# A change to a kernel

A Trainium2 kernel in raw Bass. Each change is traced through the code before it is run; then its result is given, and at the end why.

## The inputs

The reference program's inputs, by name, type and shape:

~~~text
L0_attn_x: float32 [1, 4096, 512]
L0_attn_w_qkv: float32 [1536, 512]
L0_attn_w_out: float32 [512, 512]
L0_attn_w_c1: float32 [128, 512]
L0_attn_w_c2: float32 [1, 128]
L0_ffn_w_gate: int8 [512, 2048]
L0_ffn_w_up: int8 [512, 2048]
L0_ffn_w_down: int8 [2048, 512]
L0_ffn_s_gate: float32 [2048]
L0_ffn_s_up: float32 [2048]
L0_ffn_s_down: float32 [512]
~~~

## The kernel

This version passes the check below. Parts that the changes do not touch are left out, as marked.

~~~python
from contextlib import ExitStack
import concourse.bass as bass
from concourse import mybir
F32 = mybir.dt.float32
F16 = mybir.dt.float16
BF16 = mybir.dt.bfloat16
I32 = mybir.dt.int32
ALU = mybir.AluOpType
ACT = mybir.ActivationFunctionType
AX = mybir.AxisListType
P = 128
EMB = 512
HEADS = 16
HEAD_DIM = EMB // HEADS
HALF = HEAD_DIM // 2
WINDOW = 64
INTER = 2048
EPS = 1e-5
SCALE = float(HEAD_DIM) ** -0.5
KC = EMB // P
TILE = 512
NB = TILE // P
HG = 4
NG = HEADS // HG
STEPS = NB * NG
X1_SCALE = 2.0 ** 10
MASKED = -(2.0 ** 120)
EXPONENT_BITS = 0x7F800000
SPLIT_FROM = 2
SEARCHED = (2, 3, 3)
SEARCH_FROM = 10
TURN_AT = 6
assert STEPS == INTER // P and WINDOW * 2 == P
def done(kind, instruction):
    instruction.then_inc(kind[0], 1)
def wait(kind, eng, tile, n):
    sem, per_tile = kind
    value = tile * per_tile + (n + 1)
    if isinstance(value, int) and value <= 0:
        return
    eng.wait_ge(sem, value)
def free_view(ap, dims, offset=0):
    return bass.AP(ap.tensor, ap.offset + offset, [list(ap.ap[0])] + [list(d) for d in dims])
def build(nc, x, xT, w_qkvT, w_outT, w_gate, w_up, w_down, s_gate, s_up, s_down, rope, mask_mid, mask_first,
# ... lines 45 to 47 left out
    S = x.shape[0]
    NT = S // TILE
    ctx = ExitStack()
    with ctx:
        def sb(name, shape, dt):
            return ctx.enter_context(nc.sbuf_tensor(name, shape, dt))
        def sem(name):
            return ctx.enter_context(nc.semaphore(name))
        wqkv = sb("wqkv", [P, KC, 3 * EMB], F32)
        wout = sb("wout", [P, KC, EMB], F32)
# ... lines 58 to 60 left out
        eye32 = sb("eye32", [P, P], F32)
# ... lines 62 to 75 left out
        half_power = sb("half_power", [P, 1], F32)
        xT_sb = sb("xT_sb", [P, 2, KC, P], F32)
        tables = sb("tables", [P, NB, 4, HALF], F32)
        qkT = sb("qkT", [P, 2 * NB + 1, HEADS, P], F16)
        v_own = sb("v_own", [P, NB, EMB], F32)
        v_cross = sb("v_cross", [P, NB + 1, EMB], F32)
        probs = sb("probs", [P, HG, P], F32)
        probsT = sb("probsT", [P, HG, P], F32)
        oT = sb("oT", [P, 2, KC, P], F32)
        x1 = sb("x1", [P, NB, EMB], F32)
        x1T = sb("x1T", [P, 2, KC, TILE], F16)
        fuse = sb("fuse", [P, STEPS, 2, TILE], F16)
        ffn_tmp = sb("ffn_tmp", [P, 2, TILE], F32)
        y = sb("y", [P, 2, EMB], F32)
        row_max = sb("row_max", [P, 2, HG], F32)
        neg_max = sb("neg_max", [P, 2, HG], F32)
        row_sum = sb("row_sum", [P, 2, HEADS], F32)
        inv_sum = sb("inv_sum", [P, HEADS], F32)
        stats = sb("stats", [P, 2, 6], F32)
        mean_var = sb("mean_var", [P, 2, 4], F32)
        rstd = sb("rstd", [P, 2], F32)
        x_rows = x1T[:, :, :, :].rearrange("p a k t -> p (a k t)").bitcast(F32).rearrange("p (b n) -> p b n", b=NB)
        fuse32 = fuse[:, :, :, :].rearrange("p s a t -> p (s a t)").bitcast(F32)
        ROPE_AT, SPLIT_AT = 8, 12
        rope_t = [fuse32[:, (ROPE_AT + i) * EMB:(ROPE_AT + i + 1) * EMB] for i in range(4)]
        split_at = SPLIT_AT * 2 * TILE
        qk_split = fuse[:, :, :, :].rearrange("p s a t -> p (s a t)")[:, split_at:split_at + 2 * HEADS * P]\
            .rearrange("p (z h r d) -> p z h r d", z=2, h=HEADS, r=4)
        x1_split = qkT[:, 2:4, :, :].rearrange("p s h c -> p (s h c)").rearrange("p (b z n) -> p b z n", b=NB, z=2)
        bank = [ctx.enter_context(nc.psum_tensor(f"bank{i}", [P, 512], F32)) for i in range(8)]
        bank32 = [b[:, :] for b in bank]
        bank16 = [b[:, :].bitcast(F16) for b in bank]
        S_BANK, PT_BANK, T_BANK, O_BANK = 4, 5, 6, 7
        TURN_BANKS = (PT_BANK, T_BANK, O_BANK, PT_BANK)
        def ev(name, per_tile):
            return sem(name), per_tile
        v_done = ev("v_done", NB)
        qk_done = ev("qk_done", NB)
        x1_turned = ev("x1_turned", NB)
        qk_turned = ev("qk_turned", STEPS)
        scores_done = ev("scores_done", STEPS)
        probs_turned = ev("probs_turned", STEPS)
        pv_done = ev("pv_done", STEPS)
        gate_done = ev("gate_done", STEPS)
        up_done = ev("up_done", STEPS)
        o_turned = ev("o_turned", NB)
        down_done = ev("down_done", NB)
        proj_done = ev("proj_done", NB)
        v_kept = ev("v_kept", NB)
        x1T_kept = ev("x1T_kept", NB)
        qk_high = ev("qk_high", 4 * NB)
        fuse_high = ev("fuse_high", STEPS)
        qkT_kept_s = ev("qkT_kept_s", 2 * (NB - 1))
        exp_done = ev("exp_done", 2 * STEPS)
        tanh_done = ev("tanh_done", STEPS)
        probsT_kept = ev("probsT_kept", STEPS)
        oT_kept = ev("oT_kept", NB)
        x1_high = ev("x1_high", NB)
        k_carried = ev("k_carried", 1)
        tables_scaled = ev("tables_scaled", 1)
        rope_read = ev("rope_read", NB)
        rope_done = ev("rope_done", NB)
        qk_low = ev("qk_low", NB)
        qkT_kept_v = ev("qkT_kept_v", 2 * (NB - 1) + NG)
        max_done = ev("max_done", STEPS)
        bias_done = ev("bias_done", STEPS)
        gated = ev("gated", STEPS)
        fused = ev("fused", STEPS)
        fuse_low = ev("fuse_low", STEPS)
        sum_inverted = ev("sum_inverted", NB)
        o_kept = ev("o_kept", NB)
        down_read = ev("down_read", NB)
        ln2_chain = ev("ln2_chain", 5 * NB)
        y_ready = ev("y_ready", NB)
        proj_read = ev("proj_read", NB)
        ln1_chain = ev("ln1_chain", 4 * NB)
        x1_ready = ev("x1_ready", NB)
# ... lines 153 to 162 left out
        SETUP_MAXIMA, SETUP_ALL = 5, 24
# ... lines 164 to 167 left out
        PART = NB * EMB
# ... lines 169 to 173 left out
        HALVES = 2 * (NT - 1)
# ... lines 175 to 177 left out
        def tile_rows(a):
            return x[bass.ds(a * TILE, TILE), :].rearrange("(b p) n -> p b n", p=P)
        def wait_qkT(eng, a, j, m):
            if j == NB - 1:
                wait(qkT_kept_v, eng, a, 2 * j + m)
            else:
                wait(qkT_kept_s if m % 2 else qkT_kept_v, eng, a, 2 * j + m // 2)
        def turned_qk(j, m):
            b = T_BANK if j == NB - 1 else TURN_BANKS[m]
            q_slot, k_slot = j, 2 * NB - 1 - j
            dst = free_view(qkT[:, q_slot, HG * m, :], [[(k_slot - q_slot) * HEADS * P, 2], [1, HG * P]])
            return dst, bank16[b].rearrange("p (z c) -> p z c", z=2)
        def probs_place(s, ffn):
            return probs[:, :, :] if ffn or s % 2 == 0 else ffn_tmp[:, 1, :].rearrange("p (h c) -> p h c", h=HG)
        def pt_bank(s, ffn):
            return PT_BANK if ffn or s % 2 == 0 else 1
        def probsT_place(s, ffn):
            return probsT[:, :, :] if ffn or s % 2 == 0 else ffn_tmp[:, 0, :].rearrange("p (h c) -> p h c", h=HG)
        def proj_bank(j, ffn):
            return 2 + j % 2 if ffn or j < 2 else j - 2
        def x1_bank(j, attn):
            return O_BANK if attn else (O_BANK, T_BANK, S_BANK, PT_BANK)[j]
        def score_bank(s, ffn):
            return S_BANK if ffn or s % 2 == 0 else 0
        def bodies(eng, body):
            body(0, True, False)
            with eng.Fori(1, NT) as t:
                body(t, True, True)
            body(NT, False, True)
        block = ctx.enter_context(nc.Block())
        @block.sync
        def _(sp):
            def load_xT(a, j):
                wait(qk_done, sp, a, j - 2)
                src = xT.rearrange("(k p) s -> p k s", p=P)[:, :, bass.ds(a * TILE + j * P, P)]
                sp.dma_start(xT_sb[:, j % 2, :, :], src).then_inc(xT_in[j % 2], 16)
            def load_wqkv(part):
                cols = slice(part * EMB, (part + 1) * EMB)
                sp.dma_start(wqkv[:, :, cols], w_qkvT.rearrange("(k p) n -> p k n", p=P)[:, :, cols])\
                    .then_inc(wqkv_in[part], 16)
            def load_stage(which):
                for i in which:
                    dst = stage[i].rearrange("p (b n) -> p b n", b=NB)
                    sp.dma_start(dst, tile_rows(i + 1)).then_inc(stage_in[i], 16)
            load_wqkv(2)
            def body(t, attn, ffn):
                if not attn:
                    return
                a = t
                load_xT(a, 0)
                if not ffn:
                    for src, dst in ((s_gate, s_raw[:, 0:STEPS]), (s_up, s_raw[:, STEPS:2 * STEPS]),
                                     (mask_first, raw_const[:, 2 * P:3 * P])):
                        sp.dma_start(dst, src).then_inc(const_in, 16)
                    sp.dma_start(x_rows, tile_rows(0)).then_inc(rows_in, 16)
                    load_wqkv(0)
                    load_wqkv(1)
                load_xT(a, 1)
                if ffn:
                    wait(rope_read, sp, a - 1, NB - 1)
                src = rope[bass.ds(a * TILE, TILE), :].rearrange("(b p) c -> p b c", p=P)
                sp.dma_start(tables[:, :, :, :].rearrange("p b c i -> p b (c i)"), src).then_inc(tables_in, 16)
                if not ffn:
                    load_stage(range(0, 3))
                load_xT(a, 2)
                if not ffn:
                    load_stage(range(3, 5))
                load_xT(a, 3)
                if ffn:
                    wait(up_done, sp, t - 1, STEPS - 1)
                    sp.dma_start(x_rows, tile_rows(a)).then_inc(rows_in, 16)
                else:
                    load_stage(range(5, NT - 1))
                    sp.dma_start(wout[:, :, :], w_outT.rearrange("(k p) n -> p k n", p=P)).then_inc(wout_in, 16)
                    sp.dma_start(sdown[:, :], s_down.to_broadcast([P, EMB])).then_inc(sdown_in, 16)
            bodies(sp, body)
        @block.gpsimd
        def _(pool):
# ... lines 256 to 268 left out
            def body(t, attn, ffn):
                for j in range(NB):
                    if ffn:
                        wait(ln2_chain, pool, t - 1, 5 * j + 4)
                        done(rstd2, pool.tensor_tensor(rstd[:, 1:2], mean_var[:, 1, 1:2], half_power[:, :], ALU.pow))
                    if attn:
                        wait(ln1_chain, pool, t, 4 * j + 3)
                        done(rstd1, pool.tensor_tensor(rstd[:, 0:1], mean_var[:, 0, 1:2], half_power[:, :], ALU.pow))
                    if ffn:
                        wait(y_ready, pool, t - 1, j)
                        dst = out[bass.ds((t - 1) * TILE + j * P, P), :]
                        pool.dma_start(dst, y[:, j % 2, :]).then_inc(y_moved[j % 2], 16)
            bodies(pool, body)
            for i in range(2):
                pool.wait_ge(y_moved[i], 16 * (1 + NT * NB // 2))
        @block.tensor
        def _(pe):
            def product(dst, pairs):
                for i, (lhsT, rhs) in enumerate(pairs):
                    last = pe.matmul(dst, lhsT, rhs, start=(i == 0), stop=(i == len(pairs) - 1))
                return last
            def qkv(j, part, dst):
                cols = slice(part * EMB, (part + 1) * EMB)
                return product(dst, [(xT_sb[:, j % 2, k, :], wqkv[:, k, cols]) for k in range(KC)])
            def turn_qk(a, j, m, ffn):
                b = T_BANK if j == NB - 1 else TURN_BANKS[m]
                if m == 0:
                    wait(qk_low, pe, a, j)
                if j == NB - 1:
                    wait_qkT(pe, a, *((j, m - 1) if m else (j - 1, 1)))
                elif m == 3:
                    wait_qkT(pe, a, j, 0)
                elif m == 2 and ffn:
                    wait(x1T_kept, pe, a - 1, j + 1)
                elif j:
                    wait_qkT(pe, a, j - 1, 3 if m == 0 else m)
                elif m < 2:
                    wait(oT_kept, pe, a - 1, NB - 1)
                for z in range(2):
                    for h in range(HG):
                        src = qk_split[:, z, HG * m + h, :, :].rearrange("p r d -> p (r d)")
                        last = pe.transpose(bank16[b][:, (z * HG + h) * P:(z * HG + h + 1) * P], src, eye16[:, :])
                done(qk_turned, last)
            def scores(t, a, s, ffn):
                b, g = s // NG, s % NG
                dst = bank32[score_bank(s, ffn)]
                wait_qkT(pe, a, b, g)
                if s == 0:
                    wait(k_carried, pe, a, 0)
                    wait(v_kept, pe, a, NB - 1)
                elif ffn:
                    wait(exp_done, pe, a, 2 * s - 1)
                elif s == 1:
                    wait(rope_read, pe, a, NB - 2)
                else:
                    wait(exp_done, pe, a, 2 * s - 3)
                for h in range(HG):
                    head = HG * g + h
# ... lines 327 to 333 left out
            def turn_probs(a, s, ffn):
                if s == 0:
                    wait_qkT(pe, a, NB - 2, 3)
                elif ffn:
                    wait(probsT_kept, pe, a, s - 1)
                elif s == 1:
                    wait(rope_read, pe, a, NB - 2)
                else:
                    wait(probsT_kept, pe, a, s - 2)
                for h in range(HG):
                    if h % 2 == 0:
                        wait(exp_done, pe, a, 2 * s + h // 2)
                    last = pe.transpose(bank32[pt_bank(s, ffn)][:, h * P:(h + 1) * P], probs_place(s, ffn)[:, h, :],
                                        eye32[:, :])
                done(probs_turned, last)
            def weigh_v(a, s, ffn):
                b, g = s // NG, s % NG
                wait(probsT_kept, pe, a, s)
                if g == 0 and b > 0:
                    wait(o_kept, pe, a, b - 1)
                if s == 0:
                    wait_qkT(pe, a, NB - 2, 2)
                for h in range(HG):
                    cols = slice((HG * g + h) * HEAD_DIM, (HG * g + h + 1) * HEAD_DIM)
                    for half, v in ((0, v_cross), (1, v_own)):
                        rows = slice(half * WINDOW, (half + 1) * WINDOW)
                        last = pe.matmul(bank32[O_BANK][rows, cols], probsT_place(s, ffn)[:, h, rows], v[:, b, cols],
                                         start=True, stop=True)
                done(pv_done, last)
            def inner(w, s, dst, rows=slice(0, TILE)):
                cols = slice(s * P, (s + 1) * P)
                return product(dst[:, rows], [(w[:, k, cols], x1T[:, z, k, rows]) for k in range(KC) for z in range(2)])
            def turn_o(a, j):
                wait(o_kept, pe, a, j)
                if j == 0:
                    wait(probsT_kept, pe, a, STEPS - 1)
                elif j == 1:
                    wait_qkT(pe, a, NB - 1, NG - 1)
                else:
                    wait(oT_kept, pe, a, j - 2)
                for k in range(KC):
                    last = pe.transpose(bank32[PT_BANK + j % 2][:, k * P:(k + 1) * P],
                                        v_own[:, j, k * P:(k + 1) * P], eye32[:, :])
                done(o_turned, last)
            def body(t, attn, ffn):
                a, f = t, t - 1
                for j in range(NB):
                    if attn:
                        pe.wait_ge(xT_in[j % 2], (a * (NB // 2) + (j // 2 + 1)) * 16)
                        if j == 0:
                            wait(exp_done, pe, a - 1, 2 * STEPS - 1)
                        else:
                            wait(v_kept, pe, a, j - 1)
                        if j == 0 and not ffn:
                            pe.wait_ge(wqkv_in[2], 16)
                        done(v_done, qkv(j, 2, bank32[S_BANK]))
                    if ffn:
                        wait(x1_low, pe, f, j)
                        if j == 0:
                            wait(o_kept, pe, f, NB - 1)
                        elif attn and j == 1:
                            wait(x1T_kept, pe, f, 0)
                        elif attn:
                            wait_qkT(pe, a, j - 2, 2)
                        for z in range(2):
                            for k in range(KC):
                                c = (z * KC + k) * P
                                last = pe.transpose(bank16[x1_bank(j, attn)][:, c:c + P],
                                                    x1_split[:, j, z, k * P:(k + 1) * P], eye16[:, :])
                        done(x1_turned, last)
                    if attn:
                        if j < 2:
# ... lines 406 to 420 left out
                for s in range(STEPS):
# ... lines 422 to 446 left out
                    if attn:
                        turn_probs(a, s, ffn)
                        if s and not ffn:
                            weigh_v(a, s - 1, ffn)
                    if attn and TURN_AT <= s < TURN_AT + NG:
                        turn_qk(a, NB - 1, s - TURN_AT, ffn)
                if attn:
                    weigh_v(a, STEPS - 1, ffn)
                if attn:
                    turn_o(a, 0)
                for j in range(NB):
                    if attn and j + 1 < NB:
                        turn_o(a, j + 1)
                    if ffn:
                        if j < 2:
                            wait(fuse_low, pe, f, STEPS - 2)
                        else:
                            wait(down_read, pe, f, j - 2)
                        rows = slice(j * P, (j + 1) * P)
                        for s in range(STEPS):
                            if j == 0 and s == STEPS - 1:
                                wait(fuse_low, pe, f, STEPS - 1)
                            for z in range(2):
                                last = pe.matmul(bank32[j % 2], fuse[:, s, z, rows], wd[:, s, :],
                                                 start=(s == 0 and z == 0), stop=(s == STEPS - 1 and z == 1))
                        done(down_done, last)
                    if attn:
                        if j == 0 and not ffn:
                            pe.wait_ge(wout_in, 16)
                        wait(oT_kept, pe, a, j)
                        if not ffn:
                            wait(*((rope_read, pe, a, NB - 1) if j < 2 else (exp_done, pe, a, 2 * STEPS - 1) if j == 2
                                   else (probsT_kept, pe, a, STEPS - 1)))
                        elif j < 2:
                            wait(fused, pe, f, STEPS - 1)
                        else:
                            wait(proj_read, pe, a, j - 2)
                        done(proj_done, product(bank32[proj_bank(j, ffn)],
                                                 [(oT[:, j % 2, k, :], wout[:, k, :]) for k in range(KC)]))
            body(0, True, False)
            pe.wait_ge(wffn_in, 3 * 16)
            with pe.Fori(1, NT) as t:
                body(t, True, True)
            body(NT, False, True)
        @block.scalar
        def _(act):
            def copy(dst, src, scale=1.0):
                return act.activation(dst, src, ACT.Copy, scale=scale)
            def keep_fuse_high(f, s):
                wait(fused, act, f, s)
                done(fuse_high, copy(fuse[:, s, 0, :], ffn_tmp[:, s % 2, :]))
            def keep_oT(a, j):
                wait(o_turned, act, a, j)
                wait(proj_done, act, a, j - 2)
                done(oT_kept, copy(oT[:, j % 2, :, :].rearrange("p k c -> p (k c)"), bank32[PT_BANK + j % 2]))
            def gate_tanh(f, s):
                wait(gate_done, act, f, s)
                if s >= 2:
                    wait(fuse_low, act, f, s - 2)
                done(tanh_done, act.activation(ffn_tmp[:, s % 2, :], bank32[2 * (s % 2)], ACT.Tanh,
                                                scale=tanh_scale[:, s:s + 1]))
            def split_high(a, j, parts=range(4)):
                wait(rope_done, act, a, j)
                wait(qk_turned, act, a, NG * j - 1)
                for i in parts:
                    z, odd = i // 2, i % 2
                    src = free_view(rope_t[2 * odd], [[HALF, HEADS], [0, 2], [1, HALF]], z * EMB // 2)
                    twice = slice(0, 2) if z == 0 else slice(0, 4, 2)
                    done(qk_high, copy(qk_split[:, z, :, twice, odd * HALF:(odd + 1) * HALF], src))
            def body(t, attn, ffn):
                a, f = t, t - 1
                for j in range(NB):
                    if attn:
                        if ffn:
                            wait(o_turned, act, a - 1, j)
                        if j == 0 and ffn:
                            wait(v_kept, act, a - 1, NB - 1)
                            copy(v_cross[WINDOW:P, 0, :], v_cross[WINDOW:P, NB, :])
                        wait(v_done, act, a, j)
                        copy(v_own[:, j, :], bank32[S_BANK])
                        copy(v_cross[0:WINDOW, j, :], bank32[S_BANK][0:WINDOW, :])
                        done(v_kept, copy(v_cross[WINDOW:P, j + 1, :], bank32[S_BANK][WINDOW:P, :]))
                    if ffn:
                        wait(x1_turned, act, f, j)
                        if j == 0:
                            wait(proj_read, act, f, NB - 1)
                        done(x1T_kept, copy(x1T[:, :, :, j * P:(j + 1) * P],
                                             bank16[x1_bank(j, attn)].rearrange("p (z k c) -> p z k c", z=2, k=KC)))
                    if attn:
                        if j:
                            for m in (1, 3):
                                wait(qk_turned, act, a, NG * (j - 1) + m)
                                done(qkT_kept_s, copy(*turned_qk(j - 1, m)))
                        if j < NB - 1:
                            split_high(a, j)
                for s in range(STEPS):
                    b, g = s // NG, s % NG
                    if ffn and s:
                        keep_fuse_high(f, s - 1)
                    if ffn and s:
                        gate_tanh(f, s)
                    if attn:
                        wait(bias_done, act, a, s)
                        wait(probs_turned, act, a, s - 1 if ffn else s - 2)
                        if g == 0:
                            wait(o_kept, act, a, b - 2)
                        for h in range(HG):
                            src = bank32[score_bank(s, ffn)][:, h * P:(h + 1) * P]
                            last = act.activation(probs_place(s, ffn)[:, h, :], src, ACT.Exp,
                                                  bias=neg_max[:, s % 2, h:h + 1], scale=qk_scale[:, int(ffn), 2:3],
                                                  accum_out=row_sum[:, b % 2, HG * g + h:HG * g + h + 1])
                            if h % 2:
                                done(exp_done, last)
                    if ffn and not s:
                        gate_tanh(f, s)
                    if attn and ffn:
                        wait(probs_turned, act, a, s)
                        wait(pv_done, act, a, s - 1)
                        done(probsT_kept, copy(probsT[:, :, :].rearrange("p h c -> p (h c)"), bank32[PT_BANK]))
                    if attn:
                        if 0 <= s - (SPLIT_FROM - 1) < 4:
                            split_high(a, NB - 1, [s - (SPLIT_FROM - 1)])
                if ffn:
                    keep_fuse_high(f, STEPS - 1)
                if attn:
                    keep_oT(a, 0)
                    for j in range(NB):
                        for ahead in (j + 1,) if ffn else ((1, 2, 3), (), (), ())[j]:
                            if ahead < NB:
                                keep_oT(a, ahead)
                        wait(x1_ready, act, a, j)
                        done(x1_high, copy(x1_split[:, j, 0, :], x1[:, j, :], X1_SCALE))
            act.wait_ge(consts_ready, 1)
            bodies(act, body)
        @block.vector
        def _(dve):
            def keep_qkT(a, j, m):
                wait(qk_turned, dve, a, NG * j + m)
                done(qkT_kept_v, dve.tensor_copy(*turned_qk(j, m)))
            def rope_products(a, j):
                even, odd = bank32[2 * (j % 2)], bank32[2 * (j % 2) + 1]
                heads = [[HALF, 2 * HEADS], [1, HALF]]
                def table(i):
                    return free_view(tables[:, j, i, :], [[0, 2 * HEADS], [1, HALF]])
                wait(qk_done, dve, a, j)
                wait(qk_high, dve, a, 4 * j - 1)
                for i, src in enumerate((even, odd, odd, even)):
                    last = dve.tensor_tensor(free_view(rope_t[i], heads), free_view(src, heads), table(i), ALU.mult)
                done(rope_read, last)
            def rope_sums(a, j):
                wait(rope_read, dve, a, j)
                dve.tensor_tensor(rope_t[0], rope_t[0], rope_t[1], ALU.subtract)
                done(rope_done, dve.tensor_tensor(rope_t[2], rope_t[2], rope_t[3], ALU.add))
            def split_low(a, j, parts=range(4)):
                for i in parts:
                    z, odd = i // 2, i % 2
                    wait(qk_high, dve, a, 4 * j + i)
                    part = slice(odd * HALF, (odd + 1) * HALF)
                    src = free_view(rope_t[2 * odd], [[HALF, HEADS], [0, 2], [1, HALF]], z * EMB // 2)
                    high = free_view(qk_split[:, z, 0, 0, part], [[P, HEADS], [0, 2], [1, HALF]])
                    twice = slice(2, 4) if z == 0 else slice(1, 4, 2)
                    last = dve.tensor_tensor(qk_split[:, z, :, twice, part], src, high, ALU.subtract)
                if parts[-1] == 3:
                    done(qk_low, last)
            def keep_probsT(a, s):
                wait(probs_turned, dve, a, s)
                wait(pv_done, dve, a, s - 2)
                done(probsT_kept, dve.tensor_copy(probsT_place(s, False).rearrange("p h c -> p (h c)"),
                                                   bank32[pt_bank(s, False)]))
            def search(i):
                dve.wait_ge(stage_in[i // 2], 16)
                half = stage[i // 2][:, i % 2 * PART // 2:(i % 2 + 1) * PART // 2]
                dve.tensor_reduce(half_max[:, i + 1:i + 2], half, AX.X, ALU.max,
                                  apply_absolute_value=True).then_inc(halves_searched, 1)
            def normalise_o(a, b):
                wait(pv_done, dve, a, NG * (b + 1) - 1)
                done(sum_inverted, dve.reciprocal(inv_sum[:, :], row_sum[:, b % 2, :]))
                wait(sum_inverted, dve, a, b)
                view = [[HEAD_DIM, HEADS], [1, HEAD_DIM]]
                done(o_kept, dve.tensor_tensor(free_view(v_own[:, b, :], view), free_view(bank32[O_BANK], view),
                                                free_view(inv_sum[:, :], [[1, HEADS], [0, HEAD_DIM]]), ALU.mult))
            def keep_fuse_low(f, s):
                wait(fuse_high, dve, f, s)
                done(fuse_low, dve.tensor_tensor(fuse[:, s, 1, :], ffn_tmp[:, s % 2, :], fuse[:, s, 0, :],
                                                  ALU.subtract))
            def add_x(a, j, ffn):
                wait(proj_done, dve, a, j)
                done(proj_read, dve.tensor_tensor(x1[:, j, :], bank32[proj_bank(j, ffn)], x_rows[:, j, :], ALU.add))
            def moments(chain, tile, first, rows, z):
                st, mv = stats[:, z, :], mean_var[:, z, :]
                done(chain, dve.bn_stats(st, rows))
                wait(chain, dve, tile, first)
                dve.tensor_tensor(mv[:, 0:2], st[:, 1:3], st[:, 4:6], ALU.add)
# ... lines 640 to 647 left out
            def body(t, attn, ffn):
                a, f = t, t - 1
                if attn:
                    before = qkT[:, 2 * NB, :, WINDOW:P]
                    if ffn:
                        wait_qkT(dve, a - 1, NB - 1, NG - 1)
                        dve.wait_ge(setup, SETUP_ALL)
                        done(k_carried, dve.tensor_copy(before, qkT[:, NB, :, WINDOW:P]))
# ... lines 656 to 672 left out
                for s in range(STEPS):
                    if attn:
# ... lines 675 to 677 left out
                        for h in range(HG):
                            unit = bank32[score_bank(s, ffn)][:, h * P:(h + 1) * P]
                            last = dve.tensor_tensor_reduce(out=unit, in0=unit, in1=mask[:, :], scale=1.0, scalar=MASKED,
                                                            op0=ALU.add, op1=ALU.max,
                                                            accum_out=row_max[:, s % 2, h:h + 1])
                        done(max_done, last)
                        wait(max_done, dve, a, s)
                        done(bias_done, dve.tensor_scalar(neg_max[:, s % 2, :], row_max[:, s % 2, :],
                                                           qk_scale[:, int(ffn), 3:4], None, ALU.mult))
                        if s == 0:
                            rope_products(a, NB - 1)
                        if s == 1:
                            rope_sums(a, NB - 1)
                    if ffn and s:
                        keep_fuse_low(f, s - 1)
                    if attn and s >= NG and s % NG == (0 if ffn else 1):
                        normalise_o(a, s // NG - 1)
                    if attn and not ffn and s:
                        keep_probsT(a, s - 1)
                    if attn and TURN_AT < s <= TURN_AT + NG:
                        keep_qkT(a, NB - 1, s - TURN_AT - 1)
                    if attn and not ffn and 0 <= s - SEARCH_FROM < HALVES - sum(SEARCHED):
                        search(sum(SEARCHED) + s - SEARCH_FROM)
                    if ffn:
                        tmp = ffn_tmp[:, s % 2, :]
                        wait(tanh_done, dve, f, s)
                        done(gated, dve.scalar_tensor_tensor(out=tmp, in0=tmp, scalar=1.0, in1=bank32[2 * (s % 2)],
                                                              op0=ALU.add, op1=ALU.mult))
                        wait(up_done, dve, f, s)
                        wait(gated, dve, f, s)
                        done(fused, dve.scalar_tensor_tensor(out=tmp, in0=bank32[2 * (s % 2) + 1],
                                                              scalar=fuse_scale[:, s:s + 1], in1=tmp,
                                                              op0=ALU.mult, op1=ALU.mult))
                    if attn and 0 <= s - SPLIT_FROM < 4:
                        split_low(a, NB - 1, [s - SPLIT_FROM])
                if attn and not ffn:
                    dve.wait_ge(halves_searched, HALVES)
                    dve.tensor_reduce(largest[:, 3:4], half_max[:, :], AX.X, ALU.max).then_inc(halves_searched, 1)
                    keep_probsT(a, STEPS - 1)
                if attn:
                    normalise_o(a, NB - 1)
                    if not ffn:
                        setup_others()
                if ffn:
                    keep_fuse_low(f, STEPS - 1)
                for j in range(NB):
                    rows_y, rows_x1 = y[:, j % 2, :], x1[:, j, :]
                    if ffn:
                        wait(down_done, dve, f, j)
                        dve.wait_ge(y_moved[j % 2], (f * (NB // 2) + (j // 2 + 1)) * 16)
                        done(down_read, dve.tensor_tensor(rows_y, bank32[j % 2], sdown[:, :], ALU.mult))
                        wait(down_read, dve, f, j)
                        done(ln2_chain, dve.tensor_tensor(rows_y, rows_y, rows_x1, ALU.add))
# ... lines 731 to 755 left out
            def chained(instruction):
                count[0] += 1
                instruction.then_inc(setup, 1)
                dve.wait_ge(setup, count[0])
            def to_powers(big):
                chained(dve.tensor_scalar(big, big, 1e-12, None, ALU.max))
                chained(dve.tensor_scalar(big.bitcast(I32), big.bitcast(I32), EXPONENT_BITS, None, ALU.bitwise_and))
            def scores_scales(z):
                place = [qk_scale[:, z, i:i + 1] for i in range(4)]
                chained(dve.tensor_tensor(place[0], power[:, 3 * z:3 * z + 1], power[:, 1:2], ALU.mult))
                chained(dve.tensor_scalar(place[0], place[0], 0.125, None, ALU.mult))
                chained(dve.reciprocal(place[1], place[0]))
                chained(dve.tensor_scalar(place[2], place[0], place[0], SCALE, ALU.mult, ALU.mult))
                chained(dve.tensor_scalar(place[3], place[2], -1.0, None, ALU.mult))
            def setup_others():
                dve.wait_ge(pool_setup, 3)
                to_powers(power[:, 3:4])
                scores_scales(1)
                chained(dve.tensor_scalar(carry_scale[:, :], qk_scale[:, 0, 0:1], qk_scale[:, 1, 1:2], None, ALU.mult))
                wait_qkT(dve, 0, NB - 1, NG - 1)
                wait(pv_done, dve, 0, STEPS - 1)
                last_k = qkT[:, NB, :, WINDOW:P]
                chained(dve.tensor_scalar(last_k, last_k, carry_scale[:, :], None, ALU.mult))
                chained(dve.reciprocal(fuse_inv[:, :], power[:, 2:3]))
                chained(dve.tensor_scalar(fuse_scale[:, :], fuse_scale[:, :], fuse_inv[:, :],
                                          0.5 * 2.0 ** -18 / X1_SCALE ** 2, ALU.mult, ALU.mult))
                dve.wait_ge(sdown_in, 16)
                chained(dve.tensor_scalar(sdown[:, :], sdown[:, :], power[:, 2:3], 2.0 ** 18, ALU.mult, ALU.mult))
                assert count[0] == SETUP_ALL
# ... lines 785 to 796 left out
            dve.tensor_reduce(largest[:, 2:3], fuse_scale[:, :], AX.X, ALU.max,
                              apply_absolute_value=True).then_inc(setup, 1)
            dve.wait_ge(rows_in, 16)
            dve.tensor_reduce(half_max[:, 0:1], x_rows, AX.XY, ALU.max, apply_absolute_value=True).then_inc(setup, 1)
            for part in range(2):
                dve.wait_ge(wqkv_in[part], 16)
                dve.tensor_reduce(part_max[:, part:part + 1], wqkv[:, :, part * EMB:(part + 1) * EMB], AX.XY, ALU.max,
                                  apply_absolute_value=True).then_inc(setup, 1)
            dve.wait_ge(setup, 4)
            dve.tensor_copy(largest[:, 0:1], half_max[:, 0:1])
# ... lines 807 to 811 left out
_OUT = (1, 4096, 512)
def kernel(L0_attn_x, L0_attn_w_qkv, L0_attn_w_out, L0_attn_w_c1, L0_attn_w_c2, L0_ffn_w_gate, L0_ffn_w_up,
# ... lines 814 to 831 left out
    earlier = np.where(key > row, 0.0, MASKED)
    nothing = np.full((WINDOW, WINDOW), MASKED)
# ... lines 834 to 852 left out
    args = [nc.dram_tensor(n, a.shape, mybir.dt.from_np(a.dtype), kind="ExternalInput").ap()
            for n, a in arrays.items()]
    out = nc.dram_tensor("out", (n_rows, EMB), F32, kind="ExternalOutput").ap()
# ... lines 856 to 859 left out
~~~

## The check

Each version is built for the chip and then run in the instruction-level simulator with its race detector on. The run must end, and the outputs must be finite and agree with the reference within bounds. A version can fail by a data race, a semaphore race, a deadlock, NaN or inf, wrong values, a read of memory that it has not written, or a refusal by the build. The simulator fills memory that was never written with NaN and refuses most reads of bytes that still belong to an earlier tile.

## Change 1, to the kernel above

~~~diff
--- before.py
+++ after.py
@@ -81,7 +81,8 @@
         v_cross = sb("v_cross", [P, NB + 1, EMB], F32)
         probs = sb("probs", [P, HG, P], F32)
         probsT = sb("probsT", [P, HG, P], F32)
-        oT = sb("oT", [P, 2, KC, P], F32)
+        row_sum = sb("row_sum", [P, 2, HG], F32)
+        inv_sum = sb("inv_sum", [P, 2, HG], F32)
         x1 = sb("x1", [P, NB, EMB], F32)
         x1T = sb("x1T", [P, 2, KC, TILE], F16)
         fuse = sb("fuse", [P, STEPS, 2, TILE], F16)
@@ -89,8 +90,6 @@
         y = sb("y", [P, 2, EMB], F32)
         row_max = sb("row_max", [P, 2, HG], F32)
         neg_max = sb("neg_max", [P, 2, HG], F32)
-        row_sum = sb("row_sum", [P, 2, HEADS], F32)
-        inv_sum = sb("inv_sum", [P, HEADS], F32)
         stats = sb("stats", [P, 2, 6], F32)
         mean_var = sb("mean_var", [P, 2, 4], F32)
         rstd = sb("rstd", [P, 2], F32)
@@ -118,7 +117,6 @@
         pv_done = ev("pv_done", STEPS)
         gate_done = ev("gate_done", STEPS)
         up_done = ev("up_done", STEPS)
-        o_turned = ev("o_turned", NB)
         down_done = ev("down_done", NB)
         proj_done = ev("proj_done", NB)
         v_kept = ev("v_kept", NB)
@@ -129,8 +127,8 @@
         exp_done = ev("exp_done", 2 * STEPS)
         tanh_done = ev("tanh_done", STEPS)
         probsT_kept = ev("probsT_kept", STEPS)
-        oT_kept = ev("oT_kept", NB)
         x1_high = ev("x1_high", NB)
+        o_kept = ev("o_kept", NB)
         k_carried = ev("k_carried", 1)
         tables_scaled = ev("tables_scaled", 1)
         rope_read = ev("rope_read", NB)
@@ -142,8 +140,8 @@
         gated = ev("gated", STEPS)
         fused = ev("fused", STEPS)
         fuse_low = ev("fuse_low", STEPS)
-        sum_inverted = ev("sum_inverted", NB)
-        o_kept = ev("o_kept", NB)
+        sum_inverted = ev("sum_inverted", 2 * STEPS)
+        probs_ready = ev("probs_ready", 2 * STEPS)
         down_read = ev("down_read", NB)
         ln2_chain = ev("ln2_chain", 5 * NB)
         y_ready = ev("y_ready", NB)
@@ -302,8 +300,10 @@
                     wait(x1T_kept, pe, a - 1, j + 1)
                 elif j:
                     wait_qkT(pe, a, j - 1, 3 if m == 0 else m)
-                elif m < 2:
-                    wait(oT_kept, pe, a - 1, NB - 1)
+                elif m == 0:
+                    wait(probsT_kept, pe, a - 1, STEPS - 1)
+                elif m == 1:
+                    wait_qkT(pe, a - 1, NB - 1, NG - 1)
                 for z in range(2):
                     for h in range(HG):
                         src = qk_split[:, z, HG * m + h, :, :].rearrange("p r d -> p (r d)")
@@ -342,39 +342,28 @@
                     wait(probsT_kept, pe, a, s - 2)
                 for h in range(HG):
                     if h % 2 == 0:
-                        wait(exp_done, pe, a, 2 * s + h // 2)
+                        wait(probs_ready, pe, a, 2 * s + h // 2)
                     last = pe.transpose(bank32[pt_bank(s, ffn)][:, h * P:(h + 1) * P], probs_place(s, ffn)[:, h, :],
                                         eye32[:, :])
                 done(probs_turned, last)
             def weigh_v(a, s, ffn):
                 b, g = s // NG, s % NG
                 wait(probsT_kept, pe, a, s)
-                if g == 0 and b > 0:
-                    wait(o_kept, pe, a, b - 1)
                 if s == 0:
                     wait_qkT(pe, a, NB - 2, 2)
-                for h in range(HG):
-                    cols = slice((HG * g + h) * HEAD_DIM, (HG * g + h + 1) * HEAD_DIM)
-                    for half, v in ((0, v_cross), (1, v_own)):
+                elif g == 0:
+                    wait(o_kept, pe, a, b - 1)
+                dst = bank32[O_BANK][:, g * P:(g + 1) * P]
+                for half, v in ((0, v_cross), (1, v_own)):
+                    for h in range(HG):
                         rows = slice(half * WINDOW, (half + 1) * WINDOW)
-                        last = pe.matmul(bank32[O_BANK][rows, cols], probsT_place(s, ffn)[:, h, rows], v[:, b, cols],
-                                         start=True, stop=True)
+                        cols = slice((HG * g + h) * HEAD_DIM, (HG * g + h + 1) * HEAD_DIM)
+                        last = pe.matmul(dst[h * HEAD_DIM:(h + 1) * HEAD_DIM, rows], v[:, b, cols],
+                                         probsT_place(s, ffn)[:, h, rows], start=True, stop=True)
                 done(pv_done, last)
             def inner(w, s, dst, rows=slice(0, TILE)):
                 cols = slice(s * P, (s + 1) * P)
                 return product(dst[:, rows], [(w[:, k, cols], x1T[:, z, k, rows]) for k in range(KC) for z in range(2)])
-            def turn_o(a, j):
-                wait(o_kept, pe, a, j)
-                if j == 0:
-                    wait(probsT_kept, pe, a, STEPS - 1)
-                elif j == 1:
-                    wait_qkT(pe, a, NB - 1, NG - 1)
-                else:
-                    wait(oT_kept, pe, a, j - 2)
-                for k in range(KC):
-                    last = pe.transpose(bank32[PT_BANK + j % 2][:, k * P:(k + 1) * P],
-                                        v_own[:, j, k * P:(k + 1) * P], eye32[:, :])
-                done(o_turned, last)
             def body(t, attn, ffn):
                 a, f = t, t - 1
                 for j in range(NB):
@@ -452,11 +441,7 @@
                         turn_qk(a, NB - 1, s - TURN_AT, ffn)
                 if attn:
                     weigh_v(a, STEPS - 1, ffn)
-                if attn:
-                    turn_o(a, 0)
                 for j in range(NB):
-                    if attn and j + 1 < NB:
-                        turn_o(a, j + 1)
                     if ffn:
                         if j < 2:
                             wait(fuse_low, pe, f, STEPS - 2)
@@ -473,7 +458,7 @@
                     if attn:
                         if j == 0 and not ffn:
                             pe.wait_ge(wout_in, 16)
-                        wait(oT_kept, pe, a, j)
+                        wait(o_kept, pe, a, j)
                         if not ffn:
                             wait(*((rope_read, pe, a, NB - 1) if j < 2 else (exp_done, pe, a, 2 * STEPS - 1) if j == 2
                                    else (probsT_kept, pe, a, STEPS - 1)))
@@ -482,7 +467,7 @@
                         else:
                             wait(proj_read, pe, a, j - 2)
                         done(proj_done, product(bank32[proj_bank(j, ffn)],
-                                                 [(oT[:, j % 2, k, :], wout[:, k, :]) for k in range(KC)]))
+                                                 [(v_own[:, j, k * P:(k + 1) * P], wout[:, k, :]) for k in range(KC)]))
             body(0, True, False)
             pe.wait_ge(wffn_in, 3 * 16)
             with pe.Fori(1, NT) as t:
@@ -495,10 +480,9 @@
             def keep_fuse_high(f, s):
                 wait(fused, act, f, s)
                 done(fuse_high, copy(fuse[:, s, 0, :], ffn_tmp[:, s % 2, :]))
-            def keep_oT(a, j):
-                wait(o_turned, act, a, j)
-                wait(proj_done, act, a, j - 2)
-                done(oT_kept, copy(oT[:, j % 2, :, :].rearrange("p k c -> p (k c)"), bank32[PT_BANK + j % 2]))
+            def keep_o(a, b):
+                wait(pv_done, act, a, NG * (b + 1) - 1)
+                done(o_kept, copy(v_own[:, b, :], bank32[O_BANK]))
             def gate_tanh(f, s):
                 wait(gate_done, act, f, s)
                 if s >= 2:
@@ -518,7 +502,7 @@
                 for j in range(NB):
                     if attn:
                         if ffn:
-                            wait(o_turned, act, a - 1, j)
+                            wait(proj_done, act, a - 1, j)
                         if j == 0 and ffn:
                             wait(v_kept, act, a - 1, NB - 1)
                             copy(v_cross[WINDOW:P, 0, :], v_cross[WINDOW:P, NB, :])
@@ -540,25 +524,26 @@
                         if j < NB - 1:
                             split_high(a, j)
                 for s in range(STEPS):
-                    b, g = s // NG, s % NG
                     if ffn and s:
                         keep_fuse_high(f, s - 1)
                     if ffn and s:
                         gate_tanh(f, s)
+                    if attn and not ffn and s > NG and s % NG == 1:
+                        keep_o(a, s // NG - 1)
                     if attn:
                         wait(bias_done, act, a, s)
                         wait(probs_turned, act, a, s - 1 if ffn else s - 2)
-                        if g == 0:
-                            wait(o_kept, act, a, b - 2)
                         for h in range(HG):
                             src = bank32[score_bank(s, ffn)][:, h * P:(h + 1) * P]
                             last = act.activation(probs_place(s, ffn)[:, h, :], src, ACT.Exp,
                                                   bias=neg_max[:, s % 2, h:h + 1], scale=qk_scale[:, int(ffn), 2:3],
-                                                  accum_out=row_sum[:, b % 2, HG * g + h:HG * g + h + 1])
+                                                  accum_out=row_sum[:, s % 2, h:h + 1])
                             if h % 2:
                                 done(exp_done, last)
                     if ffn and not s:
                         gate_tanh(f, s)
+                    if attn and ffn and s and s % NG == 0:
+                        keep_o(a, s // NG - 1)
                     if attn and ffn:
                         wait(probs_turned, act, a, s)
                         wait(pv_done, act, a, s - 1)
@@ -566,14 +551,12 @@
                     if attn:
                         if 0 <= s - (SPLIT_FROM - 1) < 4:
                             split_high(a, NB - 1, [s - (SPLIT_FROM - 1)])
+                if attn:
+                    keep_o(a, NB - 1)
                 if ffn:
                     keep_fuse_high(f, STEPS - 1)
                 if attn:
-                    keep_oT(a, 0)
                     for j in range(NB):
-                        for ahead in (j + 1,) if ffn else ((1, 2, 3), (), (), ())[j]:
-                            if ahead < NB:
-                                keep_oT(a, ahead)
                         wait(x1_ready, act, a, j)
                         done(x1_high, copy(x1_split[:, j, 0, :], x1[:, j, :], X1_SCALE))
             act.wait_ge(consts_ready, 1)
@@ -618,13 +601,15 @@
                 half = stage[i // 2][:, i % 2 * PART // 2:(i % 2 + 1) * PART // 2]
                 dve.tensor_reduce(half_max[:, i + 1:i + 2], half, AX.X, ALU.max,
                                   apply_absolute_value=True).then_inc(halves_searched, 1)
-            def normalise_o(a, b):
-                wait(pv_done, dve, a, NG * (b + 1) - 1)
-                done(sum_inverted, dve.reciprocal(inv_sum[:, :], row_sum[:, b % 2, :]))
-                wait(sum_inverted, dve, a, b)
-                view = [[HEAD_DIM, HEADS], [1, HEAD_DIM]]
-                done(o_kept, dve.tensor_tensor(free_view(v_own[:, b, :], view), free_view(bank32[O_BANK], view),
-                                                free_view(inv_sum[:, :], [[1, HEADS], [0, HEAD_DIM]]), ALU.mult))
+            def weights(a, s, ffn, half):
+                n = 2 * s + half
+                two = slice(2 * half, 2 * half + 2)
+                wait(exp_done, dve, a, n)
+                done(sum_inverted, dve.reciprocal(inv_sum[:, s % 2, two], row_sum[:, s % 2, two]))
+                wait(sum_inverted, dve, a, n)
+                place = probs_place(s, ffn)[:, two, :]
+                done(probs_ready, dve.tensor_tensor(place, place, free_view(inv_sum[:, s % 2, two], [[1, 2], [0, P]]),
+                                                     ALU.mult))
             def keep_fuse_low(f, s):
                 wait(fuse_high, dve, f, s)
                 done(fuse_low, dve.tensor_tensor(fuse[:, s, 1, :], ffn_tmp[:, s % 2, :], fuse[:, s, 0, :],
@@ -690,10 +675,11 @@
                             rope_sums(a, NB - 1)
                     if ffn and s:
                         keep_fuse_low(f, s - 1)
-                    if attn and s >= NG and s % NG == (0 if ffn else 1):
-                        normalise_o(a, s // NG - 1)
                     if attn and not ffn and s:
                         keep_probsT(a, s - 1)
+                    if attn:
+                        weights(a, s, ffn, 0)
+                        weights(a, s, ffn, 1)
                     if attn and TURN_AT < s <= TURN_AT + NG:
                         keep_qkT(a, NB - 1, s - TURN_AT - 1)
                     if attn and not ffn and 0 <= s - SEARCH_FROM < HALVES - sum(SEARCHED):
@@ -714,10 +700,8 @@
                     dve.wait_ge(halves_searched, HALVES)
                     dve.tensor_reduce(largest[:, 3:4], half_max[:, :], AX.X, ALU.max).then_inc(halves_searched, 1)
                     keep_probsT(a, STEPS - 1)
-                if attn:
-                    normalise_o(a, NB - 1)
-                    if not ffn:
-                        setup_others()
+                if attn and not ffn:
+                    setup_others()
                 if ffn:
                     keep_fuse_low(f, STEPS - 1)
                 for j in range(NB):
~~~

### Trace

1. Hunks in order.
   - SBUF: `oT` goes (2·4·128·4 = 4096 B). `row_sum` and `inv_sum` become `[P, 2, HG]`.
   - Semaphores: `o_turned` and `oT_kept` go. `probs_ready` arrives (32 per tile), `sum_inverted` becomes 32 per tile, and `o_kept` moves to the scalar engine.
   - `turn_qk`: new waits for j = 0, m = 0 and 1.
   - `turn_probs` waits on `probs_ready`.
   - `weigh_v` swaps its operands and writes O_BANK transposed.
   - `turn_o` and its calls go. The projection reads `v_own` after `o_kept`.
   - Scalar: `keep_oT` becomes `keep_o`, the `v_own` reload waits `proj_done`, and the exps accumulate by `s % 2`.
   - Vector: `normalise_o` becomes `weights`, twice per step.

2. Shapes in `weigh_v`. The stationary `v[:, b, cols]` is [128 keys, 32]. The moving `probsT_place(s, ffn)[:, h, rows]` is [128 keys, 64]. The output is [32, 64] at `dst[h*32:(h+1)*32, rows]`. Start partitions are 0, 32, 64, 96, which the Trainium skill's TensorE page names as the legal column tiles. All rows of the array are used, so no two row tiles share the bank. For s = 5, g = 1, channel h·32+d of chunk 1 lands at partition h·32+d, columns 128 to 255. That is what `lhsT = v_own[:, j, k*P:(k+1)*P]` needs for `wout[:, k, :]`: [channel, query]. Four g values times four h times two halves fill all 128 × 512 words before `keep_o`.

3. Does `start=True` on the second half damage the first? The skill's PSUM page says `first_mm` clears bits over bank × quadrant, not data. Each region gets one matmul and no accumulation, so cleared bits hurt nothing.

4. Normalising. The row sum belongs to a query, and in `probs` a query is a partition, so scaling `probs` before the transpose is right. For s = 3, half 1: n = 7, `two` = 2:4, and the view `[[1, 2], [0, P]]` of `inv_sum[:, 1, 2:4]` matches `place` [128, 2, 128]. On odd s in tile 0 `place` lies in `ffn_tmp[:, 1, :]`, with equal shape. The reciprocal waits `exp_done` n, and the multiply waits `sum_inverted` n. Both inputs are SBUF with all partitions starting at 0.

5. Can an exp overwrite `row_sum` or `probs` too early? Exp(s) in a full tile waits `probs_turned` s-1. That transpose waited `probs_ready` 2(s-1)+1, which follows the multiply, whose own wait followed the reciprocal. Tile 0 waits `probs_turned` s-2, and both buffers alternate there. At tile 1, s = 0 the wait is for the previous tile's step 15. `inv_sum[s%2]` is rewritten two steps later on the same FIFO engine, and by then exp(s+2) has waited on a transpose that waited for the multiply. Closed.

6. O_BANK and `v_own`. `keep_o(a, b)` waits `pv_done` 4b+3, so all readers of `v_own[:, b, :]` and writers of the bank are finished. The next writer, `weigh_v` at s = 4, 8, 12, waits `o_kept` b-1. At s = 0 it waits for the qk copy out of O_BANK. The next tile's x1 transposes wait `o_kept` f, 3. Counts: tile 0 issues `keep_o` at s = 5, 9, 13 and after the loop; full tiles at 4, 8, 12 and after. Four each, equal to NB.

7. Reload of `v_own[:, j, :]`: `wait(proj_done, act, a - 1, j)` follows the projection that reads it. The `v_cross` copies at j = 0 rest on `proj_done` 0, and TensorE completes matmuls in program order, so every `weigh_v` is past.

8. Banks once guarded by `oT_kept`. PT_BANK at j = 0, m = 0: after a full tile its last reader is the copy for `probsT_kept` 15, now waited; after tile 0, whose odd steps use bank 1, it is the copy for 14, which the same wait covers. T_BANK at m = 1: its last reader is `keep_qkT(3, 3)`, waited through `wait_qkT(..., NB - 1, NG - 1)`. In tile 0 the values are -16+16 = 0 and -10+6+3+1 = 0, so both return. m = 3 waits `wait_qkT(pe, a, j, 0)`. In the closing body x1 transposes use T, S and PT; `scores` at s = 15 waited qkT (3, 3), `turn_probs` 15 waited exps through `probs_ready`, and `weigh_v` 15 waited `probsT_kept` 15.

9. Deadlock in tile 0? Step 4: vector runs bias(4), `keep_probsT(3)`, then `weights(4)`, which needs exp(4). Exp(4) needs bias(4) and `probs_turned` 2. PE then turns probs 4 and weighs 3. At s = 5 scalar runs `keep_o(0)` before exp(5); it needs `pv_done` 3, already reachable. PE `weigh_v(4)` at step 5 needs `o_kept` 0, issued before exp(5). `keep_probsT(4)` at vector step 5 needs `probs_turned` 4 and `pv_done` 2. No cycle.

10. Deadlock in a full tile? Vector step s waits exp(s) before `gated` s. Exp(s) needs `gate_tanh(s)`, that is `gate_done` s and `fuse_low` s-2, and `probs_turned` s-1; all come earlier. At s = 0 exp precedes `gate_tanh`. At s = 4 `keep_o(0)` needs `pv_done` 3, which the following probsT copy waits on anyway. `turn_qk(3, 0)` at PE step 6 needs `qk_low` from vector step 5. `keep_qkT(3, 0)` at vector step 7 follows `weights(7)`, and the PE's `turn_qk(3, 1)` comes after `turn_probs(7)`. PE lines 422 to 446 are unseen, but a block there would have to wait on `gated` or `fused` of the same step to close a cycle, and nothing printed suggests it.

11. Tile 0's loans of `ffn_tmp`: tile 1's tanh writes slots 0 and 1. Scalar's last `keep_o` waited `pv_done` 15, after both the probs transpose and the probsT reads. `setup_others` keeps its own `pv_done` 15 wait after losing `normalise_o` in front.

12. Left-out lines might still name `oT` or the old sums (`stage` is defined there); nothing printed does. Semaphores fall by one net, and SBUF shrinks.

13. Weighing: no fault found. The riskiest new access is the overwrite of `v_own[:, b, :]` with O transposed while tokens of V are still wanted; `wait(pv_done, act, a, NG * (b + 1) - 1)` closes it before, and `wait(proj_done, act, a - 1, j)` after. The remaining risk is in the unseen PE step lines. The forecast is a pass.

Verdict before the run: it passes the check (chance of passing: 88 in 100).

### Result

The version passed the check.

## Why change 1 passed

A near version failed with a data race:

~~~text
PsumBankConflict: PSUM bank conflict (core 0): PE WRITE(bank7) and the earlier Activation READ(bank7) both use PSUM bank 7, partitions 0-31, and nothing orders them: the earlier instruction is Activation instruction #44 and engine PE is only synchronized with Activation instructions through #43.
Prior Instruction I-2804 : ACT Activation wait:S[pv_done]>=1 out=[dt.float32@v_own_set:[[2048, 128], [1, 128]]] in=[dt.float32@bank7_set:[[512, 128], [1, 128]], 0, 1, 0] func=ActivationFunctionType.Copy  update:S[o_kept]++1
[cut]
~~~

From that version to this one (the hunks that bear on the fault; 4 others are left out):

~~~diff
--- before.py
+++ after.py
@@ -192,6 +192,4 @@
         def probsT_place(s, ffn):
             return probsT[:, :, :] if ffn or s % 2 == 0 else ffn_tmp[:, 0, :].rearrange("p (h c) -> p h c", h=HG)
-        def output_place(s):
-            return bank32[O_BANK][:, s % 2 * P:(s % 2 + 1) * P]
         def proj_bank(j, ffn):
             return 2 + j % 2 if ffn or j < 2 else j - 2
@@ -354,7 +352,7 @@
                 if s == 0:
                     wait_qkT(pe, a, NB - 2, 2)
-                elif s > 1:
-                    wait(o_kept, pe, a, s - 2)
-                dst = output_place(s)
+                elif g == 0:
+                    wait(o_kept, pe, a, b - 1)
+                dst = bank32[O_BANK][:, g * P:(g + 1) * P]
                 for half, v in ((0, v_cross), (1, v_own)):
                     for h in range(HG):
@@ -483,8 +481,7 @@
                 wait(fused, act, f, s)
                 done(fuse_high, copy(fuse[:, s, 0, :], ffn_tmp[:, s % 2, :]))
-            def keep_o(a, s):
-                wait(pv_done, act, a, s)
-                b, g = s // NG, s % NG
-                done(o_kept, copy(v_own[:, b, g * P:(g + 1) * P], output_place(s)))
+            def keep_o(a, b):
+                wait(pv_done, act, a, NG * (b + 1) - 1)
+                done(o_kept, copy(v_own[:, b, :], bank32[O_BANK]))
             def gate_tanh(f, s):
                 wait(gate_done, act, f, s)
@@ -532,4 +529,6 @@
                     if ffn and s:
                         gate_tanh(f, s)
+                    if attn and not ffn and s > NG and s % NG == 1:
+                        keep_o(a, s // NG - 1)
                     if attn:
                         wait(bias_done, act, a, s)
@@ -544,6 +543,6 @@
                     if ffn and not s:
                         gate_tanh(f, s)
-                    if attn and s > int(not ffn):
-                        keep_o(a, s - 1 - int(not ffn))
+                    if attn and ffn and s and s % NG == 0:
+                        keep_o(a, s // NG - 1)
                     if attn and ffn:
                         wait(probs_turned, act, a, s)
~~~

The change could most easily have broken at O_BANK (bank 7), written by PE and now read by Activation. All four groups of a block fill it, `dst = bank32[O_BANK][:, g * P:(g + 1) * P]`. One copy empties it after `wait(pv_done, act, a, NG * (b + 1) - 1)`, and the next block's first write waits `wait(o_kept, pe, a, b - 1)`. So PE and Activation never use the bank unordered.

The near version used two ranges of 128 columns, `s % 2 * P`, as slots and waited only for `o_kept` of `s - 2`. In the message Activation #44 waits `pv_done` >= 1 and reads 128 columns of bank 7: this is `keep_o(0, 0)`. It was issued at step 2, after the exps of step 2. PE's `turn_probs` of step 2 had synchronised it with those exps, which fits "through #43". The PE write is likely `weigh_v` of step 1, which follows that transpose and had no `o_kept` wait. It wrote columns 128 to 255, and nothing ordered it after the read of columns 0 to 127.

The deciding rule is that two engines must be ordered per bank and 32-partition quadrant, and disjoint columns do not help. The message and the Trainium skill's PSUM page agree on it. On a chip the page gives `PSUM_COLLISION` and mostly wrong data for the reader. The passing version was not run on a chip.

The trace in hindsight. The forecast was right. Step 6 decided it: it orders both directions of the bank 7 handover, with four `keep_o` calls per tile, though it never states that the bank, not the column range, is the unit.

Step 10 has one false sentence: a hidden block "would have to wait on `gated` or `fused` of the same step to close a cycle". For s > 0 `exp` of s follows `gate_tanh` of s, so a gate product waiting on `exp_done` of the same step would close one too. That step, and step 12 on leftover uses of `oT`, rested on left-out lines. The pass settles both for the simulator: no deadlock, and no left-out use that breaks the build.

To carry over. When a PSUM bank passes between TensorE and a reader on another engine, check that every write waits for the last read of the whole bank in the same quadrants, even where the two touch different columns.
